# A change to a kernel

A Trainium2 kernel in raw Bass. Each change is traced through the code before it is run; then its result is given, and at the end why.

## The inputs

The reference program's inputs, by name, type and shape:

~~~text
L0_attn_x: float32 [16, 512, 128]
L0_attn_wave_w: float32 [16, 128]
L0_attn_wave_b: float32 [16]
L0_attn_kernel_w: float32 [512, 128]
L0_attn_kernel_b: float32 [512]
L0_attn_out_w: float32 [128, 128]
L0_ffn_w12: float32 [8, 512, 128]
L0_ffn_w3: float32 [8, 128, 256]
L0_ffn_gate_w: float32 [8, 128]
L0_c: float32 [16, 128]
L0_wmod: float32 [128, 768]
~~~

## The kernel

This version passes the check below. Parts that the changes do not touch are left out, as marked.

~~~python
import concourse.bass as bass
from concourse import mybir
from contextlib import ExitStack
B, L, C = 16, 512, 128
HEADS, D, TAPS, BINS = 8, 16, 32, 64
P = 128
RES = 8
HP = 64
PAIRS = B // 2
NJ = L // P
TILES = RES * HEADS
NR = PAIRS * RES
NT = PAIRS * TILES
# ... lines 14 to 16 left out
EDGES = BINS - 1
KALL = HEADS * PADK
ROWS = 32
# ... lines 20 to 23 left out
SCALE = 2.0 ** 27
GATE = 2.0 ** 90
EXPERTS, FF = 8, 256
HALVES = FF // P
TOP = 2
ASSIGNED = TOP * B * L
# ... lines 30 to 35 stand in the diff
EPS = 1e-5
MAX_FREQ, MIN_FREQ = 16.0, 1.0
def unit_order():
    order = [("ht", 0, 0), ("ht", 0, 1)] + [("ptt", 0, n) for n in range(4)] + [("count", 0), ("dl", 0, 0), ("dl", 0, 1)]
    for T in range(NT):
        i, R, r, h = T // TILES, T // HEADS, T // HEADS % RES, T % HEADS
# ... lines 42 to 48 left out
        if h >= 6 and r == 3 and i:
            order.append(("h2", i - 1, h - 6))
        if h >= 6 and i + 1 < PAIRS:
            order += {2: [("ht", i + 1, h - 6)], 4: [("ptt", i + 1, h - 6)], 5: [("ptt", i + 1, h - 4)], 6: [("dl", i + 1, h - 6)]}.get(r, [])
    return order + [("h2", PAIRS - 1, 0), ("h2", PAIRS - 1, 1)]
def side_order():
    order = [("wave", 0), ("bins", 0), ("bins", 1)]
    for T in range(NT):
        i, R, r, h = T // TILES, T // HEADS, T // HEADS % RES, T % HEADS
# ... lines 58 to 85 left out
def build(nc, x, wave_wT, wave_b, kern_wT, kern_b, out_wT, w12T, w3T, gateT, cT, wmod,
# ... lines 87 to 89 left out
    def rows(ap, extra):
        return bass.AP(ap.tensor, ap.offset, [list(ap.ap[0])] + [list(e) for e in extra])
# ... lines 92 to 100 left out
    slots = nc.dram_tensor("slot_scratch", [EXPERTS * CAP + SPARE * P, ROW], fp32, kind="Internal")
    yscr = nc.dram_tensor("y_scratch", [ASSIGNED + (EXPERTS + SPARE) * P, C], fp32, kind="Internal")
    ctx = ExitStack()
    with ctx:
        def sb(name, shape, dt=fp32):
            return ctx.enter_context(nc.sbuf_tensor(name, shape, dt))
# ... lines 107 to 113 left out
        tokpos = sb("tokpos", [P, RES + 1])
        ident = sb("ident", [P, P])
        identb = sb("identb", [P, P], bf16)
        iota = sb("iota", [P, EXPERTS])
# ... lines 118 to 128 left out
        mb = sb("mb", [P, 6, C])
        mb1 = sb("mb1", [P, 2, C])
        stats = sb("stats", [P, 2, RES, 6])
        mv = sb("mv", [P, 2, RES, 2])
        var = sb("var", [P, 2, RES])
        rstd = sb("rstd", [P, 2, RES])
# ... lines 135 to 163 left out
        hrow = sb("hrow", [P, TOP, RES, ROW])
        xo = sb("xo", [P, RES, C])
# ... lines 166 to 177 left out
        idrow = sb("idrow", [P, TOP, RES])
        trash = sb("trash", [P, EXPERTS + SPARE])
        tiles = sb("tiles", [P, SLOT_TILES + 1])
        rk = sb("rk", [P, RES + 1, EXPERTS])
        first = sb("first", [P, EXPERTS])
# ... lines 183 to 185 left out
        spots = sb("spots", [P, TOP, RES])
        spotu = sb("spotu", [P, TOP * RES], u32)
        padu = sb("padu", [P, EXPERTS], u32)
        fill = sb("fill", [P, EXPERTS])
        filli = sb("filli", [P, EXPERTS], i32)
        fillt = sb("fillt", [P, EXPERTS], i32)
        ntile = sb("ntile", [P, EXPERTS])
        upto = sb("upto", [P, 2, EXPERTS])
        hop = sb("hop", [P, EXPERTS])
# ... lines 195 to 200 stand in the diff
        flat = kn[:, :, :, :].rearrange("p s h k -> p (s h k)")
        wm = flat[:, 0:6 * C]
        stage = att[:, :, :].rearrange("p a n -> p (a n)")
        stages = [stage[:, 0:1024], stage[:, 1024:1536], stage[:, 1536:1536 + QUAD * EDGES]]
        zeros = flat[:, QUAD * 512:QUAD * 512 + KALL]
        w12 = flat[:, 0:EXPERTS * 2 * FF]
        w3 = hgr[:, PAIRS % 2, :]
        xt = dl[:, :, :, :, :].rearrange("p s j h k -> p (s j h k)")[:, 0:XRING * ROW].rearrange("p (s n) -> p s n", s=XRING)
        zrow = att[:, :, :].rearrange("p a n -> p (a n)")[:, 0:EXPERTS * ROW].rearrange("p (e n) -> p e n", n=ROW)
        xT = ee[:, 0, 0:2 * P].rearrange("p (s n) -> p s n", s=2)
        sh = ee[:, 1, :].rearrange("p (s n) -> p s n", s=2)
        hid = aw[:, 0, 0:512].rearrange("p (s n) -> p s n", s=2)
        hidT = aw[:, 1, 0:512].rearrange("p (s n) -> p s n", s=2)
        yrow = aw[:, 2, 0:YRING * P].rearrange("p (s n) -> p s n", s=YRING)
        idu = sb("idu", [P, XRING], u32)
        y1 = att[:, 0:4, :].rearrange("p a n -> p (a n)").rearrange("p (s n) -> p s n", s=2)
        y2 = att[:, 4:8, :].rearrange("p a n -> p (a n)").rearrange("p (s n) -> p s n", s=2)
        xm = [xc[:, 0, :], xc[:, 1, :], xc[:, 2, :]] + [ht[:, n, :, :].rearrange("p r t -> p (r t)") for n in range(2)]
        xm += [t[:, :, :].rearrange("p r c -> p (r c)") for t in (hx, h2t, xo)]
        gbm = yt[:, 0:RES // 2, :].rearrange("p r n -> p (r n)").rearrange("p (f c) -> p f c", c=C)
# ... lines 221 to 227 stand in the diff
        s_stage = [sem(f"stage_loaded{n}") for n in range(3)]
        s_in, s_late, s_kw = sem("modulation_inputs_loaded"), sem("late_consts_loaded"), sem("k_weights_scaled")
        s_fm, s_mp = sem("first_modulation_ready"), sem("first_modulation_on_rows")
        s_xl, s_rs1, s_rs2, s_h = sem("x_loaded"), sem("first_deviation"), sem("second_deviation"), sem("h_ready")
        s_c1, s_c2 = sem("first_centred"), sem("second_centred")
        s_in1, s_in2 = sem("first_inverse_ready"), sem("second_inverse_ready")
# ... lines 234 to 245 left out
        s_ga, s_ow, s_xo, s_gc, s_sc = sem("gains_loaded"), sem("out_weights_scaled"), sem("x_new"), sem("h2_ready"), sem("scores_read")
        s_oh, s_gd, s_tg, s_gate = (sem("choice_masks"), sem("score_gap"), sem("gap_tanh"),
                                           sem("gates_in_rows"))
        s_sd = sem("side_product")
        s_kept, s_m1, s_ch, s_pch = sem("pair_kept"), sem("first_modulation_loaded"), sem("dve_step"), sem("pool_step")
        s_rk, s_hk, s_slot, s_scat = sem("ranks_read"), sem("rows_ready"), sem("spots_ready"), sem("rows_scattered")
        s_w, s_spare, s_pad2, s_tab = sem("expert_weights_loaded"), sem("spare_filled"), sem("pad_spots_ready"), sem("tile_table_ready")
        s_pads = [sem(f"pads_scattered{e}") for e in range(EXPERTS)]
        s_zrow = sem("zero_rows_ready")
        s_xt = [sem(f"slots_loaded{n}") for n in range(XRING)]
        s_xp, s_xe, s_hp, s_si, s_hid = sem("slots_turned"), sem("slots_evicted"), sem("hidden_product"), sem("silu_ready"), sem("hidden_ready")
        s_up, s_ue, s_zp, s_ze, s_idu = sem("hidden_turned"), sem("hidden_evicted"), sem("expert_product"), sem("expert_rows"), sem("targets_ready")
# ... lines 258 to 274 left out
        def _(sp):
# ... lines 276 to 296 left out
            for n in range(SPARE):
                sp.dma_start(slots[EXPERTS * CAP + n * P:EXPERTS * CAP + n * P + P, :], hrow[:, 0, n, :]).then_inc(s_spare, 16)
# ... lines 299 to 315 left out
            def modulation_in(i):
# ... lines 317 to 319 left out
                for b in range(2):
                    sp.dma_start(mb[HP * b:HP * b + HP, :, :].rearrange("p a c -> p (a c)"), row[b]).then_inc(s_modld, 16)
            def gains_in(i):
                if i:
                    sp.wait_ge(s_ow, i)
                for b in range(2):
                    sp.dma_start(gab[:, b, :], bass.AP(modscr, (2 * i + b) * 6 * C + 2 * C, [[0, P], [1, C]])).then_inc(s_ga, 16)
# ... lines 327 to 356 left out
            def kept_out(i):
                sp.wait_ge(s_xo, 2 * i + 2)
                sp.dma_start(xscr[i, :, :], xo[:, :, :].rearrange("p r c -> p (r c)")).then_inc(s_kept, 16)
# ... lines 360 to 369 left out
            for i in range(PAIRS):
                for r in range(RES):
# ... lines 372 to 376 left out
                    if r == 1 and i:
                        kept_out(i - 1)
# ... lines 379 to 391 left out
                        bins_in(R + 2)
            sp.wait_ge(s_kf, NR)
            sp.wait_ge(s_kd, NR)
# ... lines 395 to 407 stand in the diff
                at = spots_of[j % 4]
                if j >= XRING:
                    sp.wait_ge(s_ze, j - XRING + 1)
                    sp.wait_ge(s_idu, j - XRING + 1)
                sp.dma_start(xt[:, s, :], slots[bass.ds(at, P), :]).then_inc(s_xt[s], 16)
# ... lines 413 to 418 left out
            def fetch(f, s):
                for k, dst in enumerate((y1, y2)):
                    o = (k * PAIRS + f) * RES * P
                    sp.dma_start(dst[:, s, :], yscr[o:o + RES * P, :].rearrange("(p r) c -> p (r c)", r=RES)).then_inc(s_xf[s], 16)
            def store(f):
                sp.wait_ge(s_o, f + 1)
# ... lines 425 to 432 stand in the diff
            for n in range(YRING):
                sp.wait_ge(s_ys[n], 16 * len(range(n, SLOT_TILES, YRING)))
            fetch(0, 0)
# ... lines 436 to 443 left out
        def _(pool):
# ... lines 445 to 453 left out
            def step(ins):
                steps_done[0] += 1
                ins.then_inc(s_pch, 1)
                pool.wait_ge(s_pch, steps_done[0])
            def polished(which, i):
                pool.wait_ge(s_rs1 if which == 0 else s_rs2, i + 1)
# ... lines 460 to 466 left out
                pool.tensor_scalar(shift[:, which, :], t, -1.0, None, ALU.mult).then_inc(s_in1 if which == 0 else s_in2, 1)
# ... lines 468 to 472 left out
            def first_norm(i, half):
                pool.wait_ge(s_c1, RES * (i - 1) + RES // 2 * (half + 1))
# ... lines 475 to 478 left out
            def second_norm(i, half):
                pool.wait_ge(s_c2, RES * i + RES // 2 * (half + 1))
                last = modulated(hrow[:, 0, :, 0:C], mb[:, 4, :], mb[:, 3, :], half)
                if half:
                    last.then_inc(s_gc, 1)
            def out_weights(i):
# ... lines 485 to 487 left out
                pool.tensor_tensor(owg[:, :, :].rearrange("p (b g) c -> p b g c", b=2), ow[:, :, :].rearrange("p (b g) c -> p b g c", b=2),
                                   rows(gab[:, 0, :], [[C, 2], [0, HALF], [1, C]]), ALU.mult).then_inc(s_ow, 1)
            def rows_kept(i):
                pool.wait_ge(s_gc, i + 1)
                pool.tensor_copy(hrow[:, 1, :, 0:C], hrow[:, 0, :, 0:C])
                pool.tensor_scalar(hrow[:, :, :, C], idrow[:, :, :], float(i * RES * P), None, ALU.add).then_inc(s_hk, 1)
            def gates(i):
                pool.wait_ge(s_tg, i + 1)
                pool.tensor_scalar(hrow[:, 0, :, C + 1], tg[:, :], 0.5, 0.5, ALU.mult, ALU.add)
                pool.tensor_scalar(hrow[:, 1, :, C + 1], tg[:, :], -0.5, 0.5, ALU.mult, ALU.add).then_inc(s_gate, 1)
            def scattered(i, r, pace):
                pool.wait_ge(s_aw, pace)
                if r == 0:
                    pool.wait_ge(s_slot, i + 1)
                    pool.wait_ge(s_hk, i + 1)
                    pool.wait_ge(s_gate, i + 1)
                for k in range(TOP):
                    pool.indirect_dma_start(out=slots[:, :], out_offset=bass.IndirectOffsetOnAxis(ap=spotu[:, k * RES + r:k * RES + r + 1], axis=0),
                                            in_=hrow[:, k, r, :], in_offset=None).then_inc(s_scat, 16)
# ... lines 507 to 538 left out
            def edge_terms(R):
# ... lines 540 to 544 left out
                pool.tensor_tensor(kr[:, R % 2, :], kr[:, R % 2, :], kd[:, R % 2, :], ALU.mult).then_inc(s_kr, 1)
            def ends(R):
                k = kn[:, R % KRING, :, :]
                pool.wait_ge(s_eld[R % 2], 16 * (R // 2 + 1))
                pool.tensor_scalar(ka[:, R % 2, :, 0], k[:, :, LO], TAPS * SCALE, None, ALU.mult).then_inc(s_kf, 1)
# ... lines 550 to 554 left out
            pool.tensor_copy(identb[:, :], ident[:, :]).then_inc(s_set, 1)
# ... lines 556 to 561 left out
            pool.tensor_copy(hrow[:, 0, 0:SPARE, C], trash[:, EXPERTS:EXPERTS + SPARE]).then_inc(s_zrow, 1)
# ... lines 563 to 569 left out
            for i in range(PAIRS):
                last, more = i - 1, i + 1 < PAIRS
                for r in range(RES):
# ... lines 573 to 595 left out
                    if r == 0:
                        if more:
                            polished(0, i + 1)
                        if i >= 2:
                            scattered(i - 2, 6, R * HEADS + 6)
                    if r == 1 and i:
                        polished(1, last)
                    if r == 1 and more:
# ... lines 604 to 607 left out
                    if r == 3:
                        if more:
                            params(i + 1)
                        if i:
                            rows_kept(last)
                    if r == 5 and i:
                        scattered(last, 0, R * HEADS + 5)
                    if r == 6 and i:
                        scattered(last, 2, R * HEADS + 5)
                    if r == 7 and i:
# ... lines 618 to 638 stand in the diff
                pool.indirect_dma_start(out=yscr[:, :], out_offset=bass.IndirectOffsetOnAxis(ap=idu[:, s:s + 1], axis=0),
                                        in_=yrow[:, y, :], in_offset=None).then_inc(s_ys[y], 16)
        @block.scalar
        def _(act):
# ... lines 643 to 645 left out
            for n in range(2):
                act.activation(mod[:, n * 384:n * 384 + 384], ps[n][0:B, 0:384], ACT.Copy).then_inc(s_silu, 1)
            act.wait_ge(s_stage[0], 16)
            act.activation(cn[:, :, :].rearrange("p q n -> p (q n)"), stages[0], ACT.Copy).then_inc(s_cast, 1)
            def h_turned(i, n):
                act.wait_ge(s_at, UNIT["ht", i, n] + 1)
                act.activation(ht[:, i % 2, 4 * n:4 * n + 4, :].rearrange("p r t -> p (r t)"), ps_t[UNIT["ht", i, n] % 2][:, :], ACT.Copy).then_inc(s_ev, 1)
            def centred(which, i, r):
                if r == 0:
                    act.wait_ge(s_in2 if which else s_in1, i + 1)
                    if which and i:
                        act.wait_ge(s_scat, 16 * TOP * RES * i)
                    elif which:
# ... lines 659 to 662 left out
                src = xo[:, r, :] if which else xc[:, i % 3, r * C:r * C + C].rearrange("p (h d) -> p h d", d=D)
                dst = hrow[:, 0, r, 0:C] if which else by_head(hx[:, r, :])
                act.activation(dst, src, ACT.Identity, bias=shift[:, which, r:r + 1], scale=rstd[:, which, r:r + 1]).then_inc(s_c2 if which else s_c1, 1)
            def waves(i):
                act.wait_ge(s_wv, i + 1)
                act.activation(freq[:, :, :], rows(wv[:, 0, 0:1], [[2, TILES]]), ACT.Tanh, scale=0.5)
                act.activation(rows(x3[:, 0, 2:3], [[3, TILES]]), rows(wv[:, 0, 1:2], [[2, TILES]]), ACT.Tanh).then_inc(s_tanh, 1)
            def params_turned(i, n):
                act.wait_ge(s_at, UNIT["ptt", i, n] + 1)
                act.activation(ptt[:, i % 2, 4 * n:4 * n + 4, :].rearrange("p r t -> p (r t)"), ps_t[UNIT["ptt", i, n] % 2][:, :], ACT.Copy).then_inc(s_ev, 1)
            def steps_turned(i, b):
                act.wait_ge(s_at, UNIT["dl", i, b] + 1)
                act.activation(dl[:, i % 2, :, :, D * b:D * b + D], ps_t[UNIT["dl", i, b] % 2][:, :].rearrange("p (j d h) -> p j h d", h=HEADS, d=D),
                               ACT.Copy).then_inc(s_ev, 1)
            def h2_turned(i, n):
                act.wait_ge(s_at, UNIT["h2", i, n] + 1)
                act.activation(h2t[:, 4 * n:4 * n + 4, :].rearrange("p r t -> p (r t)"), ps_t[UNIT["h2", i, n] % 2][:, :], ACT.Copy).then_inc(s_ev, 1)
            def gap_tanh(i):
                act.wait_ge(s_gd, i + 1)
                if i:
                    act.wait_ge(s_gate, i)
                act.activation(tg[:, :], gd[:, :], ACT.Tanh, scale=0.5).then_inc(s_tg, 1)
            def counted(R):
                act.wait_ge(s_at, UNIT["count", R] + 1)
                if R >= 2:
                    act.wait_ge(s_kr, R - 1)
                act.activation(en[:, R % 2, :], ps_t[UNIT["count", R] % 2][:, 0:HEADS * EDGES], ACT.Identity, scale=SCALE).then_inc(s_ev, 1)
            def gap(T):
# ... lines 691 to 694 left out
                act.activation(ps_s[T % BANKS][:, :], ps_s[T % BANKS][:, :], ACT.Relu, scale=f27[:, i % 2, r, h:h + 1]).then_inc(s_e, 1)
            def tile_evicted(T):
# ... lines 697 to 700 left out
                act.activation(att[:, h, :], ps_t[UNIT["tile", T] % 2][:, :], ACT.Copy).then_inc(s_ev, 1)
            def edge_evicted(R, g):
# ... lines 703 to 705 left out
                act.activation(att[:, HEADS + g, :], ps_t[UNIT["edge", R, g] % 2][:, :], ACT.Copy).then_inc(s_ev, 1)
            def copied(R):
# ... lines 708 to 711 left out
                act.activation(yt[:, r, :], ps_y[:, 0:HALF * P], ACT.Copy).then_inc(s_yy, 1)
# ... lines 713 to 722 left out
            for T in range(NT):
                i, R, r, h = T // TILES, T // HEADS, T // HEADS % RES, T % HEADS
                last, more = i - 1, i + 1 < PAIRS
# ... lines 726 to 729 left out
                if h == 1 and R + 1 < NR:
                    counted(R + 1)
# ... lines 732 to 737 left out
                if i:
                    if 1 <= h + RES * (r - 2) <= RES:
                        centred(1, last, h + RES * (r - 2) - 1)
                    if r == 3 and h >= 6:
                        h2_turned(last, h - 6)
                    if (r, h) == (4, 5):
                        gap_tanh(last)
                if more:
# ... lines 746 to 751 left out
                    if r == 4 and h >= 6:
                        params_turned(i + 1, h - 6)
                    if r == 5 and h >= 6:
                        params_turned(i + 1, h - 4)
# ... lines 756 to 764 stand in the diff
                    act.wait_ge(s_hid, j - 1)
                act.activation(sh[:, j % 2, :], ps_h[j % 2][:, 0:FF], ACT.Silu).then_inc(s_si, 1)
            def hidden_out(j):
# ... lines 768 to 780 stand in the diff
                    silu(j + 1)
# ... lines 782 to 787 stand in the diff
            pe.wait_ge(s_silu, 1)
            for n in range(2):
                nc.tensor.matmul(ps[n][0:B, 0:384], cs[:, :], wm[:, n * 384:n * 384 + 384], start=True, stop=True).then_inc(s_modps, 1)
            pe.wait_ge(s_fm, 1)
            for b in range(2):
                last = nc.tensor.matmul(side[HP * b:HP * b + HP, 0:2 * C], rows(ident[0:B, b:b + 1], [[0, HP]]), mod[:, 0:2 * C], start=True, stop=True)
# ... lines 794 to 805 left out
            def aside(*tag):
# ... lines 807 to 809 left out
                if u:
# ... lines 811 to 813 left out
                    elif old[0] == "rank":
                        pe.wait_ge(s_rk, old[1] + 1)
                    elif old[0] == "out":
                        pe.wait_ge(s_xo, 2 * old[1] + old[2] + 1)
                    elif old[0] == "gate":
                        pe.wait_ge(s_sc, old[1] + 1)
# ... lines 820 to 829 left out
            def h2_turned(i, n):
                if n == 0:
                    pe.wait_ge(s_gc, i + 1)
                bank = unit("h2", i, n)
                for r in range(4):
                    last = nc.tensor.transpose(bank[:, r * P:r * P + P], hrow[:, 0, 4 * n + r, 0:C], ident[:, :])
                last.then_inc(s_at, 1)
# ... lines 837 to 933 left out
            def scores(i):
                pe.wait_ge(s_ev, EVICTION["h2", i, 1])
                if i == 0:
                    pe.wait_ge(s_late, NLATE)
                bank = aside("gate", i)
                for r in range(RES):
                    last = nc.tensor.matmul(bank[:, r * 8:r * 8 + 8], h2t[:, r, :], gw[:, :], start=True, stop=True)
                last.then_inc(s_sd, 1)
            def ranks(i):
                pe.wait_ge(s_oh, i + 1)
                bank = aside("rank", i)
                nc.tensor.matmul(bank[:, 0:(RES + 1) * EXPERTS], tri[:, 0, :], both[:, :, :].rearrange("p r e -> p (r e)"), start=True, stop=False)
                for r in range(RES):
                    n = RES - r
                    last = nc.tensor.matmul(bank[:, (r + 1) * EXPERTS:(RES + 1) * EXPERTS], tri[:, 1, :],
                                            rows(both[:, r, 0:1], [[0, n], [1, EXPERTS]]), start=False, stop=(r == RES - 1))
                last.then_inc(s_sd, 1)
# ... lines 951 to 966 left out
            for T in range(NT):
                i, R, r, h = T // TILES, T // HEADS, T // HEADS % RES, T % HEADS
                last, more = i - 1, i + 1 < PAIRS
# ... lines 970 to 992 left out
                if i:
                    if (r, h) == (0, 7):
                        outputs(last, 1)
                    if r == 3 and h >= 6:
                        h2_turned(last, h - 6)
                    if (r, h) == (4, 1):
                        scores(last)
                    if (r, h) == (5, 1):
                        ranks(last)
                if more:
# ... lines 1003 to 1010 left out
                    if r == 6 and h >= 6:
                        steps_turned(i + 1, h - 6)
                if (r, h) == (6, 1):
# ... lines 1014 to 1028 stand in the diff
                    pe.wait_ge(s_hid, j - 1)
# ... lines 1030 to 1053 stand in the diff
                                                                                min_val=0, max_val=EXPERTS - 1)[1]
                if j + 2 < SLOT_TILES:
                    slots_turned(j + 2)
                if 0 <= j + 1 < SLOT_TILES:
                    hidden(j + 1)
                if 0 <= j < SLOT_TILES:
                    hidden_turned(j)
                if 0 <= j - 1 < SLOT_TILES:
                    second(j - 1)
        @block.vector
        def _(dve):
            n = [0]
            base = [0]
            def link(ins):
                n[0] += 1
                ins.then_inc(s_ch, 1)
                dve.wait_ge(s_ch, base[0] + n[0])
            def fence():
                nc.vector.memset(cell[:, :], 0.0)
            def spread(which, src, n):
                for r in range(4 * n, 4 * n + 4):
                    ins = nc.vector.bn_stats(stats[:, which, r, :], src[:, r * C:r * C + C])
                link(ins)
            def deviation(which, done):
                fence()
                for r in range(RES):
                    ins = nc.vector.bn_aggr(mv[:, which, r, :], stats[:, which, r, :])
                link(ins)
                nc.vector.tensor_tensor(var[:, which, :], rows(mv[:, which, 0, 1:2], [[2, RES]]), tiny[:, :], ALU.add).then_inc(done, 1)
# ... lines 1083 to 1096 left out
            nc.vector.tensor_scalar(mod[:, C:2 * C], mod[:, C:2 * C], 1.0, None, ALU.add).then_inc(s_fm, 1)
            dve.wait_ge(s_in1, 1)
            for r in range(RES):
                ins = nc.vector.tensor_scalar(by_head(hx[:, r, :]), xc[:, 0, r * C:r * C + C].rearrange("p (h d) -> p h d", d=D), mv[:, 0, r, 0:1], rstd[:, 0, r:r + 1], ALU.subtract, ALU.mult)
# ... lines 1101 to 1103 left out
            nc.vector.tensor_tensor(hx[:, :, :], hx[:, :, :], rows(side[:, 0:1], [[0, RES], [1, C]]), ALU.add).then_inc(s_h, 1)
            dve.wait_ge(s_silu, 3)
            link(nc.vector.tensor_scalar(mod[:, 4 * C:5 * C], mod[:, 4 * C:5 * C], 1.0, None, ALU.add))
            for a in (2, 5):
# ... lines 1108 to 1112 left out
                nc.vector.tensor_tensor(g, msign[:, :], mabs[:, :], ALU.mult).then_inc(s_mod, 1)
# ... lines 1114 to 1116 left out
            nc.vector.tensor_scalar(kbias[:, :], kbias[:, :], 1 / SCALE, None, ALU.mult).then_inc(s_kw, 1)
            dve.wait_ge(s_late, NLATE)
            link(nc.vector.tensor_scalar(first[:, :], iota[:, :], float(CAP), None, ALU.mult))
            def ranks_read(i):
                dve.wait_ge(s_sd, SIDE["rank", i] + 1)
                link(nc.vector.tensor_copy(rk[:, :, :].rearrange("p r e -> p (r e)"), side[:, 0:(RES + 1) * EXPERTS]))
                nc.vector.memset(cell[:, :], 0.0).then_inc(s_rk, 1)
            def spotted(i, part):
                if part == 0:
                    link(nc.vector.tensor_tensor(spot[:, :, :], rk[:, 0:RES, :], rows(first[:, :], [[0, RES], [1, EXPERTS]]), ALU.add))
                    nc.vector.tensor_tensor(first[:, :], first[:, :], rk[:, RES, :], ALU.add)
                    nc.vector.tensor_tensor(spot1[:, :, :], oh1[:, :, :], spot[:, :, :], ALU.mult)
                    link(nc.vector.tensor_tensor(spot2[:, :, :], oh2[:, :, :], spot[:, :, :], ALU.mult))
                else:
                    nc.vector.reduce_sum(spots[:, 0, :], spot1[:, :, :], AX.X)
                    link(nc.vector.reduce_sum(spots[:, 1, :], spot2[:, :, :], AX.X))
                    if i:
                        dve.wait_ge(s_scat, 16 * TOP * RES * i)
                    nc.vector.tensor_copy(spotu[:, :], spots[:, :, :].rearrange("p k r -> p (k r)")).then_inc(s_slot, 1)
            def waves(i):
                dve.wait_ge(s_sd, SIDE["wave", i] + 1)
                nc.vector.tensor_tensor(wv[:, :, :], side[:, 0:RES * 16].rearrange("p (r w) -> p r w", w=16),
                                        rows(wbias[:, :], [[0, RES], [1, 2 * HEADS]]), ALU.add).then_inc(s_wv, 1)
            def periods(i):
                dve.wait_ge(s_tanh, i + 1)
                half = (MAX_FREQ - MIN_FREQ) / 2
                f = freq[:, :, :].rearrange("p r h -> p (r h)")
                link(nc.vector.scalar_tensor_tensor(f, f, half, middle[:, :], ALU.mult, ALU.add))
                nc.vector.reciprocal(rows(x3[:, 0, 0:1], [[3, TILES]]), f).then_inc(s_fa, 1)
            def binned(R):
# ... lines 1147 to 1151 left out
                nc.vector.tensor_tensor(kn[:, R % KRING, :, LO:LO + BINS], side[:, :].rearrange("p (h k) -> p h k", k=BINS),
                                        kbias[:, :].rearrange("p (h k) -> p h k", k=BINS), ALU.add).then_inc(s_kn, 1)
            def weighted(T):
# ... lines 1155 to 1163 left out
                for a, b, o in ((0, r, 0), (r, RES, 1)):
                    if a < b:
                        ins = nc.vector.scalar_tensor_tensor(dst[:, a:b, :], src[:, a:b, :], -TAPS * SCALE,
                                                             rows(ks[:, R % 2, h, o:o + 1], [[0, b - a], [1, HP]]), ALU.max, ALU.mult)
                ins.then_inc(s_aw, 1)
# ... lines 1169 to 1174 left out
            def new_x(i, n):
                dve.wait_ge(s_sd, SIDE["out", i, n] + 1)
                if i:
                    dve.wait_ge(s_kept, 16 * i)
                nc.vector.tensor_tensor(xo[:, 4 * n:4 * n + 4, :].rearrange("p r c -> p (r c)"), side[:, :],
                                        xc[:, i % 3, 4 * n * C:4 * n * C + 4 * C], ALU.add).then_inc(s_xo, 1)
            def scores(i):
                dve.wait_ge(s_sd, SIDE["gate", i] + 1)
                link(nc.vector.tensor_copy(sc[:, :, :], side[:, 0:RES * 8].rearrange("p (r e) -> p r e", e=8)))
                nc.vector.memset(cell[:, :], 0.0).then_inc(s_sc, 1)
                for r in range(RES):
                    ins = nc.vector.max(top[:, r, :], sc[:, r, :])
                link(ins)
            def choices(i):
                fence()
                for r in range(RES):
                    ins = nc.vector.max_index(topi[:, r, :], top[:, r, :], sc[:, r, :])
                link(ins)
                if i:
                    dve.wait_ge(s_tg, i)
                nc.vector.tensor_tensor(gd[:, :], rows(top[:, 0, 0:1], [[8, RES]]), rows(top[:, 0, 1:2], [[8, RES]]), ALU.subtract).then_inc(s_gd, 1)
            def masks(i):
                link(nc.vector.tensor_copy(topf[:, :, :], topi[:, :, :]))
                it = rows(iota[:, :], [[0, RES], [1, EXPERTS]])
# ... lines 1199 to 1204 stand in the diff
            binned(1)
            for T in range(2):
                weighted(T)
            for T in range(NT):
                i, R, r, h = T // TILES, T // HEADS, T // HEADS % RES, T % HEADS
                last, more = i - 1, i + 1 < PAIRS
                if T + 2 < NT:
# ... lines 1212 to 1216 left out
                if more:
# ... lines 1218 to 1227 left out
                if i:
# ... lines 1229 to 1234 left out
                    if (r, h) == (4, 2):
                        scores(last)
                    if (r, h) == (4, 4):
                        choices(last)
                    if (r, h) == (4, 5):
                        masks(last)
                    if (r, h) == (5, 2):
                        ranks_read(last)
                    if (r, h) == (5, 3):
# ... lines 1244 to 1249 stand in the diff
                    second_spread(i, 0)
            i = PAIRS - 1
# ... lines 1252 to 1300 stand in the diff
                    dve.wait_ge(s_up, j - 1)
                nc.vector.tensor_tensor(hid[:, j % 2, :], sh[:, j % 2, :], ps_h[j % 2][:, FF:2 * FF], ALU.mult).then_inc(s_hid, 1)
            def targets(j):
                s = j % XRING
                dve.wait_ge(s_xt[s], 16 * (j // XRING + 1))
                if j >= XRING:
                    dve.wait_ge(s_ys[j % YRING], 16 * ((j - XRING) // YRING + 1))
                nc.vector.tensor_copy(idu[:, s:s + 1], xt[:, s, C:C + 1]).then_inc(s_idu, 1)
# ... lines 1309 to 1311 left out
            for j in range(SLOT_TILES):
                if j + 2 < SLOT_TILES:
                    slots_out(j + 2)
# ... lines 1315 to 1320 stand in the diff
                dve.wait_ge(s_xf[s], 32 * (f // 2 + 1))
                if f >= 2:
                    dve.wait_ge(s_out[s], 16 * (f // 2))
                link(nc.vector.tensor_tensor(xf[:, s, :], y1[:, s, :], y2[:, s, :], ALU.add))
                link(nc.vector.tensor_tensor(xf[:, s, :].rearrange("p (r c) -> p r c", c=C), xf[:, s, :].rearrange("p (r c) -> p r c", c=C),
                                             rows(gbm[:, f, :], [[0, RES], [1, C]]), ALU.mult))
                nc.vector.tensor_tensor(xf[:, s, :], xf[:, s, :], xm[f], ALU.add).then_inc(s_o, 1)
def kernel(**inputs):
# ... lines 1329 to 1342 left out
    ends = np.zeros((ROWS, EDGES))
# ... lines 1344 to 1399 left out
~~~

## The check

Each version is built for the chip and then run in the instruction-level simulator with its race detector on. The run must end, and the outputs must be finite and agree with the reference within bounds. A version can fail by a data race, a semaphore race, a deadlock, NaN or inf, wrong values, a read of memory that it has not written, or a refusal by the build. The simulator fills memory that was never written with NaN and refuses most reads of bytes that still belong to an earlier tile.

## Change 1, to the kernel above

~~~diff
--- before.py
+++ after.py
@@ -30,6 +30,7 @@
 CAP = B * L + P
 SLOT_TILES = ASSIGNED // P + EXPERTS - 1
 SPARE = EXPERTS - 1
+EARLY = 104
 ROW = C + 2
 XRING = 12
 YRING = 4
@@ -195,6 +196,8 @@
         past = sb("past", [P, SLOT_TILES + 1])
         which = sb("which", [P, SLOT_TILES + 1])
         where = sb("where", [P, SLOT_TILES + 1])
+        early = sb("early", [P, EXPERTS + 1])
+        taken = sb("taken", [P, EXPERTS + 1])
         whichi = sb("whichi", [P, SLOT_TILES + 1], i32)
         wherei = sb("wherei", [P, SLOT_TILES + 1], i32)
         cell = sb("cell", [P, 1])
@@ -221,7 +224,7 @@
         xf = ka[:, :, :, :].rearrange("p s h k -> p s (h k)")
         ps = [pb(f"ps{n}") for n in range(8)]
         ps_s, ps_t, ps_y, side = ps[0:BANKS], ps[4:6], ps[6], ps[7]
-        ps_x, ps_h, ps_u, ps_z = ps[0:2], ps[2:4], ps[4:6], ps[6:8]
+        ps_x, ps_u, ps_h, ps_z = ps[0], ps[1], ps[2:4], ps[6]
         s_const, s_mod, s_modst, s_modld = sem("consts_loaded"), sem("mod_done"), sem("mod_stored"), sem("mod_loaded")
         s_silu, s_modps, s_zero = sem("silu_done"), sem("mod_product"), sem("edges_zeroed")
         s_cast, s_set = sem("const_cast"), sem("setup_done")
@@ -395,13 +398,9 @@
             sp.dma_start(w12, w12T).then_inc(s_w, 16)
             sp.wait_ge(s_y, 2 * HALF * NR)
             sp.dma_start(w3.rearrange("p (k c) -> p k c", c=C), w3T.rearrange("k p c -> p k c")).then_inc(s_w, 16)
-            kept_out(PAIRS - 1)
-            sp.wait_ge(s_kept, 16 * PAIRS)
             spots_of = [None] * 4
             def slots_in(j):
                 s = j % XRING
-                if j < EXPERTS:
-                    sp.wait_ge(s_pads[j], 16)
                 if j % 4 == 0:
                     spots_of[:] = nc.values_load_multi_w_load_instructions(wherei[0:1, j:j + 4], engines=(mybir.EngineType.SP,),
                                                                            min_val=0, max_val=EXPERTS * CAP + (SPARE - 1) * P)[1]
@@ -425,8 +424,18 @@
                 sp.dma_start(oflat[f, :, :], xf[:, f % 2, :]).then_inc(s_out[f % 2], 16)
             sp.wait_ge(s_tab, 1)
             sp.wait_ge(s_spare, 16 * SPARE)
-            sp.wait_ge(s_scat, 16 * TOP * RES * PAIRS)
+            sp.wait_ge(s_scat, 16 * TOP * RES * (PAIRS - 1))
             for j in range(SLOT_TILES):
+                if j == XRING:
+                    kept_out(PAIRS - 1)
+                if j == 2 * XRING:
+                    sp.wait_ge(s_kept, 16 * PAIRS)
+                    sp.wait_ge(s_sc, PAIRS)
+                if j == EARLY:
+                    sp.wait_ge(s_tab, 2)
+                    sp.wait_ge(s_scat, 16 * TOP * RES * PAIRS)
+                    for e in range(EXPERTS):
+                        sp.wait_ge(s_pads[e], 16)
                 slots_in(j)
                 if j >= 2 * XRING and j - 2 * XRING < PAIRS:
                     kept_in(j - 2 * XRING)
@@ -618,21 +627,32 @@
                         scattered(last, 4, R * HEADS + 5)
             i = PAIRS - 1
             for r in range(5, RES):
-                scattered(i - 1, r, NT)
+                scattered(i - 1, r, NT - 2 * (RES - r))
             polished(1, i)
             pool.wait_ge(s_yy, NR)
             pool.memset(zrow[:, :, 0:C], 0.0)
             pool.memset(zrow[:, :, C + 1:ROW], 0.0)
             step(pool.tensor_copy(zrow[:, :, C], trash[:, 0:EXPERTS]))
-            rows_kept(i)
-            gates(i)
-            for r in range(RES):
-                scattered(i, r, NT)
-            pool.wait_ge(s_pad2, 1)
-            for e in range(EXPERTS):
+            def last_scattered(n):
+                r, k = n // TOP, n % TOP
+                if n == 0:
+                    pool.wait_ge(s_slot, i + 1)
+                pool.indirect_dma_start(out=slots[:, :], out_offset=bass.IndirectOffsetOnAxis(ap=spotu[:, k * RES + r:k * RES + r + 1], axis=0),
+                                        in_=hrow[:, k, r, :], in_offset=None).then_inc(s_scat, 16)
+            def pads_out(e):
+                if e == 0:
+                    pool.wait_ge(s_pad2, 1)
                 pool.indirect_dma_start(out=slots[:, :], out_offset=bass.IndirectOffsetOnAxis(ap=padu[:, e:e + 1], axis=0),
                                         in_=zrow[:, e, :], in_offset=None).then_inc(s_pads[e], 16)
             for j in range(SLOT_TILES):
+                if j == 5:
+                    rows_kept(i)
+                if j == 12:
+                    gates(i)
+                if 17 <= j < 17 + TOP * RES:
+                    last_scattered(j - 17)
+                if 33 <= j < 33 + EXPERTS:
+                    pads_out(j - 33)
                 s, y = j % XRING, j % YRING
                 pool.wait_ge(s_ze, j + 1)
                 pool.wait_ge(s_idu, j + 1)
@@ -756,9 +776,6 @@
                     if r == 6 and h >= 6:
                         steps_turned(i + 1, h - 6)
             copied(NR - 1)
-            for n in range(2):
-                h2_turned(PAIRS - 1, n)
-            gap_tanh(PAIRS - 1)
             def silu(j):
                 act.wait_ge(s_hp, j + 1)
                 if j >= 2:
@@ -768,13 +785,13 @@
                 act.wait_ge(s_up, j + 1)
                 if j >= 2:
                     act.wait_ge(s_zp, j - 1)
-                act.activation(hidT[:, j % 2, :], ps_u[j % 2][:, 0:FF], ACT.Copy).then_inc(s_ue, 1)
+                act.activation(hidT[:, j % 2, :], ps_u[:, 0:FF], ACT.Copy).then_inc(s_ue, 1)
             def rows_out(j):
                 s, y = j % XRING, j % YRING
                 act.wait_ge(s_zp, j + 1)
                 if j >= YRING:
                     act.wait_ge(s_ys[y], 16 * (j // YRING))
-                act.activation(yrow[:, y, :], ps_z[j % 2][:, 0:C], ACT.Identity, scale=xt[:, s, C + 1:C + 2]).then_inc(s_ze, 1)
+                act.activation(yrow[:, y, :], ps_z[:, 0:C], ACT.Identity, scale=xt[:, s, C + 1:C + 2]).then_inc(s_ze, 1)
             silu(0)
             for j in range(SLOT_TILES):
                 if j + 1 < SLOT_TILES:
@@ -782,6 +799,10 @@
                 hidden_out(j)
                 if j:
                     rows_out(j - 1)
+                if j in (6, 7):
+                    h2_turned(PAIRS - 1, j - 6)
+                if j == 11:
+                    gap_tanh(PAIRS - 1)
             rows_out(SLOT_TILES - 1)
         @block.tensor
         def _(pe):
@@ -1014,15 +1035,11 @@
                     outputs(i, 0)
             weigh(NR - 1, 1)
             outputs(PAIRS - 1, 1)
-            for n in range(2):
-                h2_turned(PAIRS - 1, n)
-            scores(PAIRS - 1)
-            ranks(PAIRS - 1)
             def slots_turned(j):
                 pe.wait_ge(s_xt[j % XRING], 16 * (j // XRING + 1))
-                if j >= 2:
-                    pe.wait_ge(s_xe, j - 1)
-                nc.tensor.transpose(ps_x[j % 2][:, 0:P], xt[:, j % XRING, 0:C], ident[:, :]).then_inc(s_xp, 1)
+                if j >= 1:
+                    pe.wait_ge(s_xe, j)
+                nc.tensor.transpose(ps_x[:, 0:P], xt[:, j % XRING, 0:C], ident[:, :]).then_inc(s_xp, 1)
             def hidden(j):
                 pe.wait_ge(s_xe, j + 1)
                 if j >= 2:
@@ -1030,24 +1047,31 @@
                 nc.tensor.matmul(ps_h[j % 2][:, :], xT[:, j % 2, :], w12[:, bass.ds(experts[j % 8] * (2 * FF), 2 * FF)], start=True, stop=True).then_inc(s_hp, 1)
             def hidden_turned(j):
                 pe.wait_ge(s_hid, j + 1)
-                if j >= 2:
-                    pe.wait_ge(s_ue, j - 1)
+                if j >= 1:
+                    pe.wait_ge(s_ue, j)
                 for k in range(HALVES):
-                    last = nc.tensor.transpose(ps_u[j % 2][:, k * P:k * P + P], hid[:, j % 2, k * P:k * P + P], ident[:, :])
+                    last = nc.tensor.transpose(ps_u[:, k * P:k * P + P], hid[:, j % 2, k * P:k * P + P], ident[:, :])
                 last.then_inc(s_up, 1)
             def second(j):
                 pe.wait_ge(s_ue, j + 1)
-                if j >= 2:
-                    pe.wait_ge(s_ze, j - 1)
+                if j >= 1:
+                    pe.wait_ge(s_ze, j)
                 for k in range(HALVES):
-                    last = nc.tensor.matmul(ps_z[j % 2][:, 0:C], hidT[:, j % 2, k * P:k * P + P], w3[:, bass.ds(experts[j % 8] * (HALVES * C) + k * C, C)],
+                    last = nc.tensor.matmul(ps_z[:, 0:C], hidT[:, j % 2, k * P:k * P + P], w3[:, bass.ds(experts[j % 8] * (HALVES * C) + k * C, C)],
                                             start=(k == 0), stop=(k == HALVES - 1))
                 last.then_inc(s_zp, 1)
             experts = [None] * 8
             pe.wait_ge(s_tab, 1)
             pe.wait_ge(s_w, 32)
-            pe.wait_ge(s_rk, PAIRS)
             for j in range(-2, SLOT_TILES + 1):
+                if j in (6, 7):
+                    h2_turned(PAIRS - 1, j - 6)
+                if j == 9:
+                    scores(PAIRS - 1)
+                if j == 13:
+                    ranks(PAIRS - 1)
+                if j + 2 == EARLY:
+                    pe.wait_ge(s_tab, 2)
                 if (j + 2) % 4 == 0 and j + 2 < SLOT_TILES:
                     n = (j + 2) % 8
                     experts[n:n + 4] = nc.values_load_multi_w_load_instructions(whichi[0:1, j + 2:j + 6], engines=(mybir.EngineType.PE,),
@@ -1199,6 +1223,44 @@
                 nc.vector.tensor_tensor(oh1[:, :, :], it, rows(topf[:, 0, 0:1], [[8, RES], [0, EXPERTS]]), ALU.is_equal)
                 link(nc.vector.tensor_tensor(oh2[:, :, :], it, rows(topf[:, 0, 1:2], [[8, RES], [0, EXPERTS]]), ALU.is_equal))
                 nc.vector.tensor_tensor(both[:, 0:RES, :], oh1[:, :, :], oh2[:, :, :], ALU.add).then_inc(s_oh, 1)
+            def counted(more):
+                link(nc.vector.scalar_tensor_tensor(filli[:, :], iota[:, :], -float(CAP), first[:, :], ALU.mult, ALU.add))
+                link(nc.vector.tensor_scalar(fill[:, :], filli[:, :], float(more), None, ALU.add))
+                link(nc.vector.tensor_copy(fillt[:, :], fill[:, :]))
+                link(nc.vector.tensor_scalar(filli[:, :], fillt[:, :], 7, None, ALU.arith_shift_right))
+                link(nc.vector.tensor_copy(ntile[:, :], filli[:, :]))
+            def summed():
+                link(nc.vector.tensor_copy(upto[:, 0, :], ntile[:, :]))
+                for k, d in enumerate((1, 2, 4)):
+                    a, b = upto[:, k % 2, :], upto[:, 1 - k % 2, :]
+                    nc.vector.tensor_copy(b[:, 0:d], a[:, 0:d])
+                    link(nc.vector.tensor_tensor(b[:, d:EXPERTS], a[:, d:EXPERTS], a[:, 0:EXPERTS - d], ALU.add))
+            def hops():
+                link(nc.vector.tensor_scalar(hop[:, :], ntile[:, :], -float(P), float(CAP), ALU.mult, ALU.add))
+            def early_taken():
+                nc.vector.memset(early[:, 0:1], 0.0)
+                link(nc.vector.memset(taken[:, EXPERTS:EXPERTS + 1], 0.0))
+                link(nc.vector.tensor_scalar(early[:, 1:EXPERTS + 1], upto[:, 1, :], float(EARLY), None, ALU.min))
+                link(nc.vector.tensor_tensor(taken[:, 0:EXPERTS], early[:, 1:EXPERTS + 1], early[:, 0:EXPERTS], ALU.subtract))
+            def late_counted():
+                link(nc.vector.tensor_tensor(ntile[:, :], ntile[:, :], taken[:, 0:EXPERTS], ALU.subtract))
+            def late_hops():
+                hops()
+                link(nc.vector.tensor_tensor(past[:, 0:EXPERTS], taken[:, 1:EXPERTS + 1], taken[:, 0:EXPERTS], ALU.subtract))
+                link(nc.vector.scalar_tensor_tensor(hop[:, :], past[:, 0:EXPERTS], float(P), hop[:, :], ALU.mult, ALU.add))
+            def places(a, b):
+                link(nc.vector.tensor_scalar(where[:, a:b], tiles[:, 0:b - a], float(P), None, ALU.mult))
+                if a:
+                    link(nc.vector.scalar_tensor_tensor(where[:, a:b], rows(taken[:, 0:1], [[0, b - a]]), float(P), where[:, a:b], ALU.mult, ALU.add))
+                link(nc.vector.memset(which[:, a:b], 0.0))
+            def passed(a, b, e):
+                link(nc.vector.tensor_scalar(past[:, 0:b - a], tiles[:, 0:b - a], upto[:, 1, e:e + 1], None, ALU.is_ge))
+                nc.vector.scalar_tensor_tensor(where[:, a:b], past[:, 0:b - a], hop[:, e:e + 1], where[:, a:b], ALU.mult, ALU.add)
+                link(nc.vector.tensor_tensor(which[:, a:b], which[:, a:b], past[:, 0:b - a], ALU.add))
+            def table_set(a, b):
+                link(nc.vector.tensor_scalar(which[:, a:b], which[:, a:b], float(EXPERTS - 1), None, ALU.min))
+                nc.vector.tensor_copy(whichi[:, a:b], which[:, a:b])
+                nc.vector.tensor_copy(wherei[:, a:b], where[:, a:b]).then_inc(s_tab, 1)
             waves(0)
             periods(0)
             binned(0)
@@ -1244,6 +1306,20 @@
                         spotted(last, 0)
                     if (r, h) == (5, 4):
                         spotted(last, 1)
+                if i == PAIRS - 1:
+                    if (r, h) == (6, 0):
+                        counted(0)
+                    if (r, h) == (6, 1):
+                        summed()
+                    if (r, h) == (6, 2):
+                        hops()
+                        early_taken()
+                    if (r, h) == (6, 3):
+                        places(0, EARLY)
+                    if (r, h) in ((6, 4), (6, 5), (6, 6), (6, 7), (7, 0), (7, 1), (7, 2), (7, 3)):
+                        passed(0, EARLY, RES * (r - 6) + h - 4)
+                    if (r, h) == (7, 4):
+                        table_set(0, EARLY)
                 if (r, h) == (6, 2):
                     new_x(i, 0)
                 if (r, h) == (7, 5):
@@ -1252,49 +1328,28 @@
             new_x(i, 1)
             second_spread(i, 1)
             deviation(1, s_rs2)
-            dve.wait_ge(s_in2, PAIRS)
-            dve.wait_ge(s_scat, 16 * TOP * RES * i)
-            dve.wait_ge(s_gate, i)
             h2 = hrow[:, 0, :, 0:C]
-            for r in range(RES):
-                ins = nc.vector.tensor_scalar(h2[:, r, :], xo[:, r, :], mv[:, 1, r, 0:1], rstd[:, 1, r:r + 1], ALU.subtract, ALU.mult)
-            link(ins)
-            link(nc.vector.tensor_tensor(h2, h2, rows(mb[:, 4, :], [[0, RES], [1, C]]), ALU.mult))
-            nc.vector.tensor_tensor(h2, h2, rows(mb[:, 3, :], [[0, RES], [1, C]]), ALU.add).then_inc(s_gc, 1)
-            scores(i)
-            choices(i)
-            masks(i)
-            ranks_read(i)
-            spotted(i, 0)
-            spotted(i, 1)
-            link(nc.vector.tensor_scalar(fill[:, :], first[:, :], tokpos[:, RES:RES + 1], None, ALU.add))
-            nc.vector.tensor_copy(padu[:, :], fill[:, :]).then_inc(s_pad2, 1)
-            link(nc.vector.scalar_tensor_tensor(filli[:, :], iota[:, :], -float(CAP), first[:, :], ALU.mult, ALU.add))
-            link(nc.vector.tensor_scalar(fill[:, :], filli[:, :], float(P - 1), None, ALU.add))
-            link(nc.vector.tensor_copy(fillt[:, :], fill[:, :]))
-            link(nc.vector.tensor_scalar(filli[:, :], fillt[:, :], 7, None, ALU.arith_shift_right))
-            link(nc.vector.tensor_copy(ntile[:, :], filli[:, :]))
-            link(nc.vector.tensor_copy(upto[:, 0, :], ntile[:, :]))
-            for k, d in enumerate((1, 2, 4)):
-                a, b = upto[:, k % 2, :], upto[:, 1 - k % 2, :]
-                nc.vector.tensor_copy(b[:, 0:d], a[:, 0:d])
-                link(nc.vector.tensor_tensor(b[:, d:EXPERTS], a[:, d:EXPERTS], a[:, 0:EXPERTS - d], ALU.add))
-            ends = upto[:, 1, :]
-            link(nc.vector.tensor_scalar(hop[:, :], ntile[:, :], -float(P), float(CAP), ALU.mult, ALU.add))
-            nc.vector.tensor_scalar(where[:, :], tiles[:, :], float(P), None, ALU.mult)
-            link(nc.vector.memset(which[:, :], 0.0))
-            for e in range(EXPERTS):
-                link(nc.vector.tensor_scalar(past[:, :], tiles[:, :], ends[:, e:e + 1], None, ALU.is_ge))
-                nc.vector.scalar_tensor_tensor(where[:, :], past[:, :], hop[:, e:e + 1], where[:, :], ALU.mult, ALU.add)
-                link(nc.vector.tensor_tensor(which[:, :], which[:, :], past[:, :], ALU.add))
-            link(nc.vector.tensor_scalar(which[:, :], which[:, :], float(EXPERTS - 1), None, ALU.min))
-            link(nc.vector.tensor_copy(whichi[:, :], which[:, :]))
-            nc.vector.tensor_copy(wherei[:, :], where[:, :]).then_inc(s_tab, 1)
+            def last_centred(half):
+                if half == 0:
+                    dve.wait_ge(s_in2, PAIRS)
+                    dve.wait_ge(s_scat, 16 * TOP * RES * i)
+                    dve.wait_ge(s_gate, i)
+                for r in range(4 * half, 4 * half + 4):
+                    ins = nc.vector.tensor_scalar(h2[:, r, :], xo[:, r, :], mv[:, 1, r, 0:1], rstd[:, 1, r:r + 1], ALU.subtract, ALU.mult)
+                link(ins)
+            def last_scaled():
+                link(nc.vector.tensor_tensor(h2, h2, rows(mb[:, 4, :], [[0, RES], [1, C]]), ALU.mult))
+            def last_shifted():
+                nc.vector.tensor_tensor(h2, h2, rows(mb[:, 3, :], [[0, RES], [1, C]]), ALU.add).then_inc(s_gc, 1)
+            def last_fills():
+                link(nc.vector.tensor_scalar(fill[:, :], first[:, :], tokpos[:, RES:RES + 1], None, ALU.add))
+                nc.vector.tensor_copy(padu[:, :], fill[:, :]).then_inc(s_pad2, 1)
+                counted(P - 1)
             def slots_out(j):
                 dve.wait_ge(s_xp, j + 1)
                 if j >= 2:
                     dve.wait_ge(s_hp, j - 1)
-                nc.vector.tensor_copy(xT[:, j % 2, :], ps_x[j % 2][:, 0:P]).then_inc(s_xe, 1)
+                nc.vector.tensor_copy(xT[:, j % 2, :], ps_x[:, 0:P]).then_inc(s_xe, 1)
             def hidden(j):
                 dve.wait_ge(s_si, j + 1)
                 if j >= 2:
@@ -1315,6 +1370,34 @@
                 if j + 1 < SLOT_TILES:
                     hidden(j + 1)
                 targets(j)
+                if j in (1, 2):
+                    last_centred(j - 1)
+                if j == 3:
+                    last_scaled()
+                if j == 4:
+                    last_shifted()
+                if j == 9:
+                    scores(i)
+                if j == 10:
+                    choices(i)
+                if j == 11:
+                    masks(i)
+                if j == 13:
+                    ranks_read(i)
+                if j in (14, 15):
+                    spotted(i, j - 14)
+                if j == 16:
+                    last_fills()
+                if j == 17:
+                    late_counted()
+                    summed()
+                if j == 18:
+                    late_hops()
+                    places(EARLY, SLOT_TILES)
+                if 19 <= j < 19 + EXPERTS:
+                    passed(EARLY, SLOT_TILES, j - 19)
+                if j == 27:
+                    table_set(EARLY, SLOT_TILES)
             dve.wait_ge(s_xm, 16 * (3 * PAIRS - 1))
             for f in range(PAIRS):
                 s = f % 2
~~~

### Trace

1. The hunks, in order.
 - Constants: `EARLY = 104`.
 - SBUF: `early` and `taken`, nine fp32 columns each (72 bytes per partition in all).
 - PSUM: `ps_x` = ps[0], `ps_u` = ps[1], `ps_h` = ps[2:4], `ps_z` = ps[6]. ps[4:6] and ps[7] stay with `ps_t` and `side`.
 - SP: `kept_out` moves to j=12, waits on `s_kept`/`s_sc` go to j=24, `s_tab` 2, full `s_scat` and all `s_pads` go to j=104, and the start waits for seven pairs of scatters.
 - Pool: last-pair rows, gates, scatters and pads move into the expert loop at j = 5, 12, 17-32 and 33-40.
 - ACT: the two `h2_turned` calls go to j=6,7 and `gap_tanh` to j=11. `hidden_out` and `rows_out` use single banks.
 - PE: `h2_turned` at 6,7, `scores` at 9, `ranks` at 13, single-bank waits, `s_tab` 2 at j+2=104.
 - DVE: the table is built in two parts, columns `(0, EARLY)` in the main loop and `(EARLY, SLOT_TILES)` in the expert loop. Last-pair work moves to j=1..18.

2. Constants. B=16, L=512, so PAIRS=8 and ASSIGNED = 2*16*512 = 16384. SLOT_TILES = 128+7 = 135. After seven pairs 14336 rows are placed. Each of eight experts leaves at most 127 rows in a partial tile, so full tiles number at least (14336-1016)/128 = 104.06, hence 105. Are 104 full tiles always there? Yes. No early tile is partial or spare.

3. Early count. `counted(0)` at (6,0) of pair 7 follows `spotted(last, 0)` of pair 6, which adds `rk[:, RES, :]` to `first`. `filli` = first - e*CAP, shifted right by 7, gives full tiles per expert. `summed` goes 0→1→0→1 and leaves the sums in `upto[:, 1, :]`. `passed` takes e = 8*(r-6)+h-4, so (6,4) gives 0, (6,7) gives 3, (7,0) gives 4 and (7,3) gives 7. All eight run before `table_set` at (7,4).

4. Late arithmetic. `taken[e]` is the difference of clipped sums, with `taken[8]` = 0 by memset. Late `ntile` = ceil(count/128) - taken. `where` starts at 128*local + 128*taken[0], and each hop adds CAP - 128*ntile + 128*(taken[e+1]-taken[e]). On reaching e this gives e*CAP + 128*(local - passed tiles + taken[e]), which is right. After all eight: 8*CAP + 128*(local - late total). Local reaches 30 and the late total is at least 24, so at most tile 6, within `(SPARE - 1) * P`.

5. Same-engine order on DVE. The Trainium skill warns that DRAIN does not make a same-engine read-after-write safe and that a semaphore or one intervening op removes the stale read. `past` is linked before its two readers. `where` is written unlinked in `passed`, but the linked `which` instruction behind it stands before the next use. In `table_set`, `which` is linked before `whichi`. The `wherei` copy carries `s_tab`, and the `whichi` copy stands ahead of it in the strict FIFO queue. `padu` reads `fill` and the linked `filli` instruction comes before `fill` is rewritten. Closed.

6. Does SP read `slots` while scatters write it? Early tiles hold only rows of pairs 0-6, ordered by `s_scat` at 16*2*8*7 = 1792. Pair 7 scatters and pads land past each expert's full tiles. The version before already read tile 0 after `s_pads[0]` alone, with pads 1-7 possibly in flight elsewhere in the same tensor. Rows actually touched do not meet. At j=104 all scatters and pads are waited for.

7. Deadlock, by hand.
 - PE j=6 waits `s_gc` 8, given by DVE j=4. DVE j=4 needs `slots_turned(6)` and `hidden(5)`, both issued at PE j=4.
 - ACT j=6 needs `hp` 8, from PE j=6 behind its `h2_turned`. PE j=9 waits for the ACT j=7 eviction. `second(7)` at PE j=8 needs `s_ze` 7, from `rows_out(6)` at ACT j=7.
 - DVE j=9 needs the PE j=9 product. DVE choices at 10 feed ACT j=11, which feeds Pool j=12. ACT j=11 runs `rows_out(10)`, waiting for `s_ys[2]` at 32, from Pool j=6.
 - PE ranks at 13 need DVE masks at 11. Pool j=17 needs DVE j=15. DVE j=15 needs in `targets` only Pool j=3.
 - SP j=12 needs `s_ze` 1 and `s_xo` 16. `new_x(i, 1)` precedes the expert loop. SP j=104 needs `s_ze` 93, long after DVE j=27 and Pool j=40.
 No cycle.

8. Single PSUM banks. `slots_turned(j)` waits `s_xe` j, so the copy of tile j-1 has left ps[0]. `hidden_turned(j)` waits `s_ue` j, and `second(j)` waits `s_ze` j. ps[7] is no longer `ps_z`, so the late `scores` and `ranks` in `side` meet no expert product. `ps_t` likewise has no `ps_u` in it. The waits inside `outputs` are in left-out lines.

9. Reused SBUF. `h2t` and `xo` are `xm[6]` and `xm[7]`; `xm[6]` is loaded at j=30. `s_sc` 8 at j=24 shows that DVE has read the scores, thus PE has read `h2t` and centring has read `xo`. `s_kept` 128 shows that the store of `xo` landed. Closed.

10. Which table columns are written against those read? Storage is `whichi = sb("whichi", [P, SLOT_TILES + 1], i32)` and likewise `wherei`: 136 columns, 0 to 135. The old code wrote `where[:, :]`, `which[:, :]` and then all of `whichi[:, :]`, `wherei[:, :]`. The new writes are `table_set(0, EARLY)`, columns 0-103, and `table_set(EARLY, SLOT_TILES)`, columns 104-134. Nothing printed writes column 135.

11. The reads come four at a time: `wherei[0:1, j:j + 4]` when `j % 4 == 0`. First trip: 0-3. Middle, j=100: 100-103. At 104: 104-107, after `s_tab` 2. Last trip: j=132, since 132 < 135 and 132 % 4 = 0, which reads 132, 133, 134 and 135. Column 135 was never written. PE does the same with `whichi[0:1, j + 2:j + 6]` at j+2 = 132. Does not using the fourth value save it? Tile 135 does not exist, so the value drives no address, but the load instruction still reads those four bytes on both engines, and the value is also declared with `min_val=0` and a `max_val`. The unwritten fill is no valid index.

12. Could another buffer have put bytes there? Both are their own `sb` allocations under one open `ExitStack`, and no printed alias covers them. Old full-width writes made the extra column's purpose plain: it backs the last group of four.

13. Weighing. Values, ordering and PSUM reuse close in steps 3 to 9. The fault of steps 10 and 11 occurs on every schedule, at tile group 132 on SP or PE, before the outputs are finished. It should show as a read of never-written memory, or as a load outside its declared bounds, which is the same class. The doubt left is whether a register load of an unused word is checked.

Verdict before the run: it reads memory that it has not written, or goes out of bounds (chance of passing: 8 in 100).

### Result

The version failed with a data race.

~~~text
RaceCondition: Single-core race (core 0)
READ(hrow) without proper synchronization with prior op WRITE(hrow) which is Pool instruction #819, but this READ is only synchronized with Pool instructions through #804. The current op is SDMA packets on SWDGE queue 0 (qPoolDynamic) engines 0,1,2,3,4,5,6,7,8,9,10,11,12,13,14,15 (#129 on engine 0).
Prior Instruction I-5235 :  PL TensorScalarPtr wait:S[gap_tanh]>=8 out=[dt.float32@hrow_set+129:[[2080, 128], [130, 8]]] in=[dt.float32@tg_set:[[8, 128], [1, 8]], 0.5, 0.5] op0=AluOpType.mult reverse0=False op1=AluOpType.add reverse1=False apply_transpose=False is_tensor_scalar_addr=False is_scalar_tensor_tensor=False is_tensor_tensor_scan=False negate_second_output=False 
Current Instruction I-5265 :  PL DMACopy out=[dt.float32@slot_scratch_set:[[130, 67456], [1, 130]]] in=[dt.float32@hrow_set:[[2080, 128], [1, 130]], dt.uint32@spotu_set:[[16, 128], [1, 1]], R[Pool_last_index_5263]] queue=qPoolDynamic mode=Copy oob_is_err=True cce_op=AluOpType.bypass single_packet=False ant_dge_precooked=False  update:S[rows_scattered]+=16
~~~

## Trying a fix

The message pairs the first `tensor_scalar` of `gates` (Pool #819, I-5235, `hrow` offset 129 = C + 1) with the scatter of n = 0 (I-5265), which reads 130 columns at `hrow` offset 0. Its Pool ordering reaches only #804. The removed `scattered(i, r, NT)` waited on `s_slot`, `s_hk` and `s_gate`. The new `last_scattered` keeps only `s_slot`, which DVE raises without waiting for gates 8. Issue at j = 17 after j = 12 does not make the SWDGE read follow completion. The number column and second copy from `rows_kept` must be complete as well, which `s_hk` shows. One repair before n = 0 covers all sixteen scatters. Separately, steps 10 and 11 stand: column 135 lacks a write, so the late table must extend to `SLOT_TILES + 1`.

~~~diff
--- before.py
+++ after.py
@@ -638,4 +638,6 @@
                 if n == 0:
                     pool.wait_ge(s_slot, i + 1)
+                    pool.wait_ge(s_hk, i + 1)
+                    pool.wait_ge(s_gate, i + 1)
                 pool.indirect_dma_start(out=slots[:, :], out_offset=bass.IndirectOffsetOnAxis(ap=spotu[:, k * RES + r:k * RES + r + 1], axis=0),
                                         in_=hrow[:, k, r, :], in_offset=None).then_inc(s_scat, 16)
@@ -1394,9 +1396,9 @@
                 if j == 18:
                     late_hops()
-                    places(EARLY, SLOT_TILES)
+                    places(EARLY, SLOT_TILES + 1)
                 if 19 <= j < 19 + EXPERTS:
-                    passed(EARLY, SLOT_TILES, j - 19)
+                    passed(EARLY, SLOT_TILES + 1, j - 19)
                 if j == 27:
-                    table_set(EARLY, SLOT_TILES)
+                    table_set(EARLY, SLOT_TILES + 1)
             dve.wait_ge(s_xm, 16 * (3 * PAIRS - 1))
             for f in range(PAIRS):
~~~

Both waits name counts raised by Pool instructions issued at j = 5 and 12, so they order all sixteen scatters and add no cycle. The late table has 32 columns, which fit `tiles`, `past`, `where` and `which`. Column 135 is now written, as in the passing version. A race in the concurrent reads of `slots`, or in a left-out wait, could still show after j = 17. Chance of passing: 79 in 100.

The patched version passed the check.

The pass confirms that the set of edits closes the reported race and leaves nothing else that the check catches; the patched version was not run on a chip. The patch cures the fault and leaves every operation that the change moved in its new place; both waits stand once, before n = 0. Neither wait was tested alone: `gates` follows `rows_kept` on Pool, so `s_hk` may add nothing beside `s_gate`. The three column edits were not tested alone either.

## Why change 1 failed

A DMA's read of its source has to be ordered after the completion of every earlier write to the bytes that it reads. Issue order on Pool does not give that: by the Trainium skill's GPSIMD page, completion gates only what waits on the instruction's semaphore. Before the change, `s_hk` and `s_gate` under `if r == 0:` in `scattered` protected this transfer. The message names only the gate column, so a race on the rows from `rows_kept` is not shown.

Harm on a chip is unclear: the gates are issued at j=12 and the first scatter at j=17, with other Pool work between, so stale gates are not ruled out rather than likely.

The trace in hindsight. No step visited the source side of the moved scatters. Step 6 asked only about `slots`, the destination. Step 7 wrote "Pool j=17 needs DVE j=15", which is `s_slot` alone, and treated Pool solely as a deadlock question. Step 13 then counted ordering as closed in steps 3 to 9, which is false: nothing in them shows that `gates(i)` has finished when the scatters start. Listing the waits of the replaced `scattered` call would have shown two missing, besides `pool.wait_ge(s_aw, pace)`, which the patched version does not restore.

Steps 10 and 11 found a real omission, column 135, which the patched version writes through `SLOT_TILES + 1`. Whether it alone would fail the check was not run. Step 13 ranked it first, although it is met at tile group 132 and the missing waits act at Pool j=17. The counts recomputed in steps 2, 7 and 11 hold.

To carry over. When a helper that issues a Pool DMA is rewritten inline or spread over a loop, compare its waits with the old helper's one by one. For each one dropped, check that every earlier write to the DMA's source is still complete before the DMA is issued, through a wait in the helper or one already passed. This includes writes issued earlier on Pool.
